# A change to a kernel

A Trainium2 kernel in raw Bass. Each change is traced through the code before it is run; then its result is given, and at the end why.

## The inputs

The reference program's inputs, by name, type and shape:

~~~text
x: float32 [8, 256, 128]
ctx_1024: float32 [8, 1601, 128]
mask_SxS2_fk0: float32 [256, 1601]
g_xattn: float32 [1]
g_ffn: float32 [1]
L0_xattn_Wq: float32 [128, 128]
L0_xattn_bq: float32 [128]
L0_xattn_Wk: float32 [128, 128]
L0_xattn_bk: float32 [128]
L0_xattn_Wv: float32 [128, 128]
L0_xattn_bv: float32 [128]
L0_xattn_Wo: float32 [128, 128]
L0_xattn_bo: float32 [128]
L0_ffn_W_fc: float32 [512, 128]
L0_ffn_b_fc: float32 [512]
L0_ffn_A_fc: float32 [16, 128]
L0_ffn_B_fc: float32 [512, 16]
L0_ffn_W_proj: float32 [128, 512]
L0_ffn_b_proj: float32 [128]
L0_ffn_A_proj: float32 [16, 512]
L0_ffn_B_proj: float32 [128, 16]
~~~

## The kernel

This version passes the check below. Parts that the changes do not touch are left out, as marked.

~~~python
import concourse.bass as bass
from concourse import mybir
from contextlib import ExitStack
def flamingo_block(nc, io):
    fp32, bf16, i32 = mybir.dt.float32, mybir.dt.bfloat16, mybir.dt.int32
    ALU = mybir.AluOpType
    ACT = mybir.ActivationFunctionType
    AX = mybir.AxisListType
    B, S, D = io["x"].shape
    KEYS = io["ctx_1024"].shape[1]
    F = io["L0_ffn_W_fc"].shape[0]
    RANK = io["L0_ffn_A_fc"].shape[0]
    P = 128
    NH, HD = 16, D // 16
    HG = 4
    G = NH // HG
    QT = S // P
    KT = -(-KEYS // P)
    TAIL = KEYS - (KT - 1) * P
    BANK = 512
    HALF = (KEYS + 1) // 2
    PARTS = 3
    K_PART = [0, 1, 2, 0, 1, 0]
    Q_PART = [0, 0, 0, 1, 1, 2]
    TERMS = len(K_PART)
    TR = TERMS * HD
    XR = 2 * PARTS
    KR = XR + TR
    FC = F // P
    TOK = B * S
    QSCALE = float(HD) ** -0.5
    BIG = 3.0e38
# ... lines 33 to 36 left out
    CHUNKS = 2 * QT * HG
# ... lines 38 to 42 left out
    def key_rows(t):
        return P if t < KT - 1 else TAIL
# ... lines 45 to 49 left out
    with ExitStack() as ctx:
        def sb(name, shape, dt):
            return ctx.enter_context(nc.sbuf_tensor(name, shape, dt))
        def sem(name):
            return ctx.enter_context(nc.semaphore(name))
        ps = ctx.enter_context(nc.psum_tensor("ps", [P, 8, BANK], fp32))
        def bank(n):
            return ps[:, n, :]
        k_op = sb("k_op", [P, G * HG * KEYS], bf16)
        q_ops = sb("q_ops", [P, 2, G * HG * S], bf16)
        q1_op = q_ops[:, 0, :].rearrange("p (g h s) -> p g h s", g=G, h=HG)
        q2_op = q_ops[:, 1, :].rearrange("p (g s) -> p g s", g=G)
        v_in = sb("v_in", [P, KT, D], fp32)
        v_op = sb("v_op", [P, G, KT, HG, 32], fp32)
        mask_q = sb("mask_q", [P, QT, KEYS], fp32)
        maskT = sb("maskT", [P, KT, PARTS, S], bf16)
        x_all = sb("x_all", [P, QT + B * QT, D], fp32)
        x_sb = x_all[:, QT:, :]
        work = sb("work", [P, B * G * S], fp32)
        pt = sb("pt", [P, 4, HG * S], fp32)
# ... lines 70 to 76 stand in the diff
        identb = sb("identb", [P, P], bf16)
        ones_m = sb("ones_m", [P, P], bf16)
        ones_f = sb("ones_f", [PARTS, P], fp32)
        gates = sb("gates", [P, 2], fp32)
        tgates = sb("tgates", [P, 2], fp32)
        stat = sb("stat", [P, 2], fp32)
        stat_m = sb("stat_m", [P, 1], fp32)
        flag_t = sb("flag_t", [1, 1], fp32)
        rng = sb("rng", [P, 4], fp32)
# ... lines 86 to 95 left out
        mx_part = sb("mx_part", [P, 2, HG * QT, 2], fp32)
        mx_neg = sb("mx_neg", [P, 2, HG * QT], fp32)
        mx_res = sb("mx_res", [P, 2, HG * QT], fp32)
        mx_bf = sb("mx_bf", [P, 2, HG * QT, PARTS], bf16)
# ... lines 100 to 107 left out
        kv_k = k_op[:, :].rearrange("p (g h k) -> p g h k", g=G, h=HG)
        off = 2 * HG * KEYS
        k_pool = k_op[:, off:off + 2 * PARTS * KEYS].rearrange("p (b a k) -> p b a k", b=2, a=PARTS)
        v_flat = v_op[:, :, :, :, :].rearrange("p g t h c -> p (g t h c)")
        v_out = v_flat[:, 0:2 * KT * D].rearrange("p (b t d) -> p b t d", b=2, t=KT)
        k_res = v_flat[:, 2 * KT * D:2 * KT * D + KEYS]
        ot_flat = work[:, :]
        ctx_in = ot_flat[:, 0:2 * KT * D].rearrange("p (b t d) -> p b t d", b=2, t=KT)
        ctxT = ot_flat[:, 2 * KT * D:2 * KT * D + 2 * KEYS].rearrange("p (b k) -> p b k", b=2)
        pt_flat = pt[:, :, :].rearrange("p n s -> p (n s)")
        k_full = pt_flat[:, 0:2 * KEYS].rearrange("p (b k) -> p b k", b=2)
# ... lines 119 to 121 left out
        q_bf = k_op[:, 0:PARTS * TOK].rearrange("p (a s) -> p a s", a=PARTS)
        q_full = k_op[:, PARTS * TOK:(PARTS + 2) * TOK].bitcast(fp32)
        mT_full = q_ops[:, :, :].rearrange("p a s -> p (a s)")[:, 0:2 * KT * S].bitcast(fp32)
        mask0 = v_in[:, :, :].rearrange("p t d -> p (t d)")[:, 0:KEYS]
# ... lines 126 to 132 stand in the diff
        x_nT = v_flat[:, 2 * QT * D:4 * QT * D].rearrange("p (b s) -> p b s", b=2)
        x_nS = v_flat[:, 4 * QT * D:6 * QT * D].rearrange("p (b t d) -> p b t d", b=2, t=QT)
        hT = pt_flat[:, 0:2 * FC * S].rearrange("p (b c s) -> p b c s", b=2, c=FC)
        o_raw = work[:, 0:2 * S].rearrange("p (b s) -> p b s", b=2)
        o_q = work[:, 2 * S:2 * S + QT * D].rearrange("p (t d) -> p t d", t=QT)
        w0 = 2 * S + QT * D
        oT = work[:, w0:w0 + S]
        w0 = w0 + S
# ... lines 141 to 149 left out
        o_inv = sb("o_inv", [P, QT, HG], fp32)
        inv_s = sb("inv_s", [P, 4], fp32)
        a_fc = sb("a_fc", [RANK, D], fp32)
        bl_fc = sb("bl_fc", [P, FC, RANK], fp32)
        bl_pj = sb("bl_pj", [P, RANK], fp32)
        k_scr = nc.dram_tensor("k_scr", [B, NH, PARTS, HD, KEYS], bf16, kind="Internal").ap()
        q_scr = nc.dram_tensor("q_scr", [NH, PARTS, HD, B * S], bf16, kind="Internal").ap()
        v_scr = nc.dram_tensor("v_scr", [B, KT, P, D], fp32, kind="Internal").ap()
        passed = sem("passed")
        x_loaded = sem("x_loaded")
        proj_loaded = sem("proj_loaded")
        mask_loaded = sem("mask_loaded")
        ffn_loaded = sem("ffn_loaded")
        wo_loaded = sem("wo_loaded")
# ... lines 164 to 170 left out
        xn_ready = sem("xn_ready")
        xnT_ps = sem("xnT_ps")
        xnT_sb = sem("xnT_sb")
        q_ps = sem("q_ps")
        q_ev = sem("q_ev")
        q_split = sem("q_split")
        q_stored = sem("q_stored")
        clamp = sem("clamp")
        mT_hi = sem("mT_hi")
        mT_mid = sem("mT_mid")
        differ_ready = sem("differ_ready")
        q_ops_set = sem("q_ops_set")
        slot_set = sem("slot_set")
# ... lines 184 to 187 left out
        m0_split = sem("m0_split")
# ... lines 189 to 191 left out
        flag_part = sem("flag_part")
# ... lines 193 to 210 left out
        v_stored = [sem(f"v_stored{p}") for p in range(2)]
        ctxT_ps = sem("ctxT_ps")
        ctxT_sb = sem("ctxT_sb")
        k_ps = sem("k_ps")
        k_ev = sem("k_ev")
        v_ps = sem("v_ps")
        v_ev = sem("v_ev")
        k_split = sem("k_split")
        kq_loaded = [sem(f"kq_loaded{g}") for g in range(G)]
# ... lines 220 to 233 left out
        o_norm = sem("o_norm")
        oT_ps = sem("oT_ps")
        oT_ready = sem("oT_ready")
# ... lines 237 to 242 stand in the diff
        xn2_ready = sem("xn2_ready")
        work_set = sem("work_set")
        stage_ready = sem("stage_ready")
# ... lines 246 to 248 left out
        h_sb = sem("h_sb")
        out_ps = sem("out_ps")
        out_ready = sem("out_ready")
# ... lines 252 to 258 stand in the diff
                return CHUNKS * (n + 2 * LEAD) // (2 * KT)
            return range(pos(half), pos(half + 1))
        def tiles(ap, n_):
            return ap[:, QT * n_:QT * (n_ + 1), :] if isinstance(n_, int) else ap[:, bass.ds(QT * n_, QT), :]
        FIRST = CHUNKS * 2 * LEAD // (2 * KT)
        @block.sync
        def _(sp):
            sp.dma_start(x_sb[:, :, :], io["x"].rearrange("b (t p) d -> p (b t) d", p=P)).then_inc(x_loaded, 16)
            for n, w in enumerate(("Wq", "Wk", "Wv")):
# ... lines 268 to 274 stand in the diff
                full = (KT - 1) * P
                sp.dma_start(ctx_in[:, p, 0:KT - 1, :],
                             io["ctx_1024"][b, 0:full, :].rearrange("(t p) d -> p t d", p=P)).then_inc(ctx_loaded[p], 16)
                sp.dma_start(ctx_in[0:TAIL, p, KT - 1, :], io["ctx_1024"][b, full:KEYS, :]).then_inc(ctx_loaded[p], 16)
            def leave(b, p):
                settled(sp, v_ev, TT * (b + 1) + 2)
                sp.dma_start(v_scr[b, 0:KT - 1, :, :].rearrange("t p d -> p t d"), v_out[:, p, 0:KT - 1, :]).then_inc(v_stored[p], 16)
                sp.dma_start(v_scr[b, KT - 1, 0:TAIL, :], v_out[0:TAIL, p, KT - 1, :]).then_inc(v_stored[p], 16)
                settled(sp, k_split, TT * (b + 1) + 8)
                for a in range(PARTS):
                    sp.dma_start(k_scr[b, :, a, :, :], k_pool[:, p, a, :]).then_inc(k_stored[p], 16)
            load_ctx(0, 0)
            sp.dma_start(w_o[:, :], io["L0_xattn_Wo"]).then_inc(wo_loaded, 16)
            sp.dma_start(bo_all[:, :], io["L0_xattn_bo"].rearrange("(a d) -> a d", a=1).to_broadcast([P, D])).then_inc(wo_loaded, 16)
            load_ctx(1, 1)
            sp.wait_ge(consts, 4)
            sp.wait_ge(m0_split, 1)
            for a in range(PARTS):
# ... lines 293 to 304 stand in the diff
                    settled(sp, ctxT_ps, TT * (2 * i + p + 1))
                    load_ctx(2 * i + p + 2, p)
                    leave(2 * i + p, p)
            def first_rows(g):
                sp.dma_start(kv_k[0:XR, g, :, :], ext_sb[:, :].unsqueeze(1).to_broadcast([XR, HG, KEYS])).then_inc(ext_out[g], 16)
            def load_unit(b, g):
                h0 = HG * g
                for r0, np_ in ((0, 3), (3, 2), (5, 1)):
# ... lines 313 to 323 stand in the diff
            sp.wait_ge(ext_flag, 1)
            sp.wait_ge(q_ops_set, 1)
            sp.wait_ge(slot_set, 1)
            sp.wait_ge(q_stored, 16 * PARTS)
            sp.wait_ge(k_stored[0], 48 * 2)
            first_rows(0)
            load_unit(0, 0)
            leave(B - 2, 0)
            first_rows(1)
            load_unit(0, 1)
            leave(B - 1, 1)
            load_v(0)
            for p in range(2):
                sp.wait_ge(k_stored[p], 48 * (B // 2 + 1))
                sp.wait_ge(v_stored[p], 32 * (B // 2 + 1))
            for g in range(2, G):
                sp.wait_ge(slot_set, g)
                first_rows(g)
                load_unit(0, g)
            sp.dma_start(wf_in.rearrange("p (c d) -> p c d", c=FC), io["L0_ffn_W_fc"].rearrange("(c p) d -> p c d", p=P)).then_inc(weights_loaded, 16)
            sp.dma_start(wp_in, io["L0_ffn_W_proj"]).then_inc(weights_loaded, 16)
            sp.dma_start(a_pj, io["L0_ffn_A_proj"]).then_inc(weights_loaded, 16)
            with sp.Fori(1, B) as i:
                for g in range(G):
                    if g == 2:
# ... lines 349 to 351 left out
                    load_unit(i, g)
            def store_out(b, p):
                sp.dma_start(io["out"][b].rearrange("(t p) d -> p t d", p=P), out_sb[:, p, :, :]).then_inc(out_stored[p], 16)
            with sp.Fori(0, B // 2) as i:
# ... lines 356 to 361 left out
        def _(pool):
            n = [0]
            def link(ins):
                n[0] += 1
                ins.then_inc(pool_chain, 1)
                pool.wait_ge(pool_chain, n[0])
            nc.gpsimd.memset(half_neg[:, :], -0.5)
            link(nc.gpsimd.memset(ident[:, :], 0.0))
            link(nc.gpsimd.affine_select(out=ident[:, :], in_=ident[:, :], compare_op=ALU.not_equal, fill=1.0,
                                         base=0, pattern=[[-1, P]], channel_multiplier=1))
            nc.gpsimd.tensor_copy(identb[:, :], ident[:, :]).then_inc(consts, 1)
            link(nc.gpsimd.memset(ones_m[:, :], 0.0))
            nc.gpsimd.memset(ones_m[0:PARTS, :], 1.0).then_inc(consts, 1)
            nc.gpsimd.memset(ones_f[:, :], 1.0).then_inc(consts, 1)
            nc.gpsimd.memset(ext_sb[:, :], 1.0).then_inc(consts, 1)
            nc.gpsimd.memset(x_all[:, 0:QT, :], 0.0).then_inc(work_set, 1)
            pool.wait_ge(ln_ready, 1)
            link(nc.gpsimd.tensor_scalar(ln_var[:, :], ln_var[:, :], 1.0 / D, EPS, ALU.mult, ALU.add))
# ... lines 380 to 405 stand in the diff
            for t0, t1, rows in MT:
                nc.gpsimd.tensor_tensor(maskT[0:rows, t0:t1, 2, :], mT(t0, t1, rows), maskT[0:rows, t0:t1, 1, :], ALU.subtract).then_inc(mT_split, 1)
            pool.wait_ge(mT_split, 4)
            link(nc.gpsimd.memset(q_ops[:, :, :].bitcast(fp32), 0.0))
            nc.gpsimd.memset(q2_op[0:XR, :, :], 1.0).then_inc(q_ops_set, 1)
            for p in range(2):
                pool.wait_ge(v_stored[p], 32 * (B // 2 + 1))
            pool.wait_ge(k_split, TT * B + 8)
            link(nc.gpsimd.memset(v_op[:, :, :, :, :], 0.0))
            nc.gpsimd.memset(v_op[:, :, :, :, HD:HD + 1], 1.0).then_inc(v_op_set, 1)
            nc.gpsimd.memset(work[:, 0:2 * S + QT * D], 1.0).then_inc(work_set, 1)
# ... lines 417 to 421 left out
            def spread_v(b, g):
                src = v_in[:, :, HD * HG * g:HD * HG * (g + 1)].rearrange("p t (h d) -> p t h d", h=HG)
                nc.gpsimd.tensor_copy(v_op[:, g, 0:KT - 1, :, 0:HD], src[:, 0:KT - 1])
                nc.gpsimd.tensor_copy(v_op[0:TAIL, g, KT - 1, :, 0:HD], src[0:TAIL, KT - 1]).then_inc(v_op_ready, 1)
            def split_max(u, par):
# ... lines 427 to 429 left out
                nc.gpsimd.tensor_tensor(mx_res[:, par, :], mx_neg[:, par, :], mx_bf[:, par, :, 0], ALU.subtract).then_inc(mx_split, 1)
# ... lines 431 to 433 left out
                nc.gpsimd.tensor_tensor(mx_bf[:, par, :, 2], mx_res[:, par, :], mx_bf[:, par, :, 1], ALU.subtract).then_inc(mx_split, 1)
            def rstd(n_):
                settled(pool, var2, n_ + 1)
                nc.gpsimd.tensor_scalar(l_var[:, :], l_sum[:, :], 1.0 / D, EPS, ALU.mult, ALU.add).then_inc(rstd2, 1)
# ... lines 438 to 440 left out
                nc.gpsimd.tensor_tensor(xm, xm, b_pj[:, :].unsqueeze(1).to_broadcast([P, QT, D]), ALU.add).then_inc(x_out, 1)
# ... lines 442 to 463 left out
        def _(act):
            act.dma_start(gates[:, 0:1], io["g_xattn"].rearrange("(a d) -> a d", a=1).to_broadcast([P, 1])).then_inc(ffn_loaded, 16)
            act.dma_start(gates[:, 1:2], io["g_ffn"].rearrange("(a d) -> a d", a=1).to_broadcast([P, 1])).then_inc(ffn_loaded, 16)
            act.dma_start(a_fc[:, :], io["L0_ffn_A_fc"]).then_inc(ffn_loaded, 16)
            act.dma_start(bl_fc[:, :, :], io["L0_ffn_B_fc"].rearrange("(c p) r -> p c r", p=P)).then_inc(ffn_loaded, 16)
            act.dma_start(bl_pj[:, :], io["L0_ffn_B_proj"]).then_inc(ffn_loaded, 16)
            act.dma_start(b_fc[:, :], io["L0_ffn_b_fc"].rearrange("(c p) -> p c", p=P),
                          allow_slow_non_contiguous=True).then_inc(ffn_loaded, 16)
            act.dma_start(b_pj[:, :], io["L0_ffn_b_proj"].rearrange("(a d) -> a d", a=1).to_broadcast([P, D])).then_inc(ffn_loaded, 16)
            act.wait_ge(ffn_loaded, 112)
            act.activation(tgates[:, :], gates[:, :], ACT.Tanh).then_inc(tanh_ready, 1)
            for t in range(KT):
                r = key_rows(t)
                act.wait_ge(mT_ps, t + 1)
                act.activation(mT_full[0:r, t * S:(t + 1) * S], bank(6 + t % 2)[0:r, 0:S], ACT.Copy).then_inc(mT_sb, 1)
            for c in range(4):
                act.wait_ge(xnT_ps, c + 1)
                act.activation(xnT[:, c * BANK:(c + 1) * BANK], bank(c), ACT.Copy).then_inc(xnT_sb, 1)
            act.wait_ge(proj_loaded, 96)
            nc.scalar.mul(b_qk[:, 2:3], b_qk[:, 0:1], QSCALE).then_inc(act_chain, 1)
            act.wait_ge(act_chain, 1)
            for c in range(4):
                act.wait_ge(q_ps, c + 1)
                cs = slice(c * BANK, (c + 1) * BANK)
                act.activation(q_full[:, cs], bank(4 + c), ACT.Identity, bias=b_qk[:, 2:3], scale=QSCALE)
                act.activation(q_bf[:, 0, cs], bank(4 + c), ACT.Identity, bias=b_qk[:, 2:3], scale=QSCALE).then_inc(q_ev, 1)
            act.wait_ge(ext_in, 48)
            act.wait_ge(xn_ready, 1)
            def pair(i):
                for p in range(2):
                    b = 2 * i + p
                    def take_ctx(c):
                        m = TT * b + c
                        lo, hi = CH[c]
                        act.wait_ge(v_ps, m + 1)
                        act.wait_ge(ctxT_ps, m + 1)
                        act.activation(ctxT[:, p, lo:hi], bank(c % 2)[:, 0:hi - lo], ACT.Copy).then_inc(ctxT_sb, 1)
                    def take_k(c):
                        m = TT * b + c
                        lo, hi = CH[c]
                        act.wait_ge(k_split, m + 1)
# ... lines 505 to 517 stand in the diff
            for t0, t1, rows in ((0, KT - 1, P), (KT - 1, KT, TAIL)):
                act.activation(maskT[0:rows, t0:t1, 1, :], mT_full[0:rows, t0 * S:t1 * S].rearrange("p (t s) -> p t s", s=S),
                               ACT.Copy).then_inc(mT_mid, 1)
            with act.Fori(B // 4, B // 2) as i:
                pair(i)
            def take_max(u, g):
                act.wait_ge(mxT_ps, u + 1)
                act.activation(q2_op[0:PARTS, g, :], bank(6 + g % 2)[:, :].bitcast(bf16)[0:PARTS, :], ACT.Copy).then_inc(mxT_sb, 1)
            def unit(i, g, last):
                for t in range(KT):
                    step = KT * (G * i + g) + t
                    r = key_rows(t)
                    slot = (KT * g + t) % 4
                    for h in range(2):
# ... lines 532 to 534 left out
                        act.activation(pt[0:r, slot, h * BANK:(h + 1) * BANK], bank(4 + h)[0:r, :], ACT.Exp).then_inc(exp_done, 1)
# ... lines 536 to 538 left out
            with act.Fori(0, B - 1) as i:
# ... lines 540 to 544 left out
            with act.Fori(0, B // 2) as i:
                for p in range(2):
                    for c in range(FC):
                        if c % 2 == 0:
                            act.wait_ge(h_ps, FC // 2 * (2 * i + p) + c // 2 + 1)
                        act.activation(hT[:, p, c, :], bank(2 * p + c // 2)[:, (c % 2) * S:(c % 2 + 1) * S], ACT.Gelu,
                                       bias=b_fc[:, c:c + 1]).then_inc(h_sb, 1)
        @block.vector
        def _(dve):
            n = [0]
            def link(ins):
                n[0] += 1
                ins.then_inc(dve_chain, 1)
                dve.wait_ge(dve_chain, n[0])
            for s_, d_ in ((ctxT_sb, 2), (k_ev, 2), (v_ps, 8), (v_ev, 2), (k_split, 8), (pv_done, 4), (o_done, 4),
                           (k_stored[0], 48), (k_stored[1], 48), (v_stored[0], 32), (v_stored[1], 32), (out_stored[0], 16), (out_stored[1], 16),
                           (o_norm, 1), (out_ready, 1)):
                dve.sem_inc(s_, d_)
            def bc(ap):
                return ap.unsqueeze(2).to_broadcast([P, B * QT, D])
            dve.wait_ge(x_loaded, 16)
            link(nc.vector.reduce_sum(ln_sum[:, :], x_sb[:, :, :], AX.X))
            link(nc.vector.tensor_scalar(ln_mean[:, :], ln_sum[:, :], 1.0 / D, None, ALU.mult))
            link(nc.vector.tensor_tensor(qn[:, :, :], x_sb[:, :, :], bc(ln_mean[:, :]), ALU.subtract))
            link(nc.vector.tensor_tensor(qsq[:, :, :], qn[:, :, :], qn[:, :, :], ALU.mult))
            nc.vector.reduce_sum(ln_var[:, :], qsq[:, :, :], AX.X).then_inc(ln_ready, 1)
            dve.wait_ge(mask_loaded, 32)
# ... lines 572 to 578 stand in the diff
            nc.vector.tensor_tensor(m0_parts[0:1, 2 * KEYS:3 * KEYS], m0_res[0:1, :], m0_parts[0:1, KEYS:2 * KEYS], ALU.subtract).then_inc(m0_split, 1)
            link(nc.vector.reduce_max(rng[:, 2:3], mask0[:, :], AX.X))
            link(nc.vector.tensor_scalar(rng[:, 3:4], rng[:, 2:3], PLAIN_TOP, None, ALU.is_gt))
            link(nc.vector.tensor_scalar(rng[:, 2:3], rng[:, 2:3], -PLAIN_TOP, None, ALU.is_lt))
            dve.wait_ge(mT_sb, KT)
# ... lines 584 to 604 stand in the diff
                        dve.wait_ge(k_ev, m + 1 + 2)
                        nc.vector.tensor_tensor(k_res[:, lo:hi], k_full[:, p, lo:hi], k_pool[:, p, 0, lo:hi], ALU.subtract).then_inc(ksub, 1)
                        dve.wait_ge(ksub, 2 * m + 1)
# ... lines 608 to 629 stand in the diff
                lo = half * HALF
                width = min(HALF, KEYS - lo)
                pos = CHUNKS * u + c
                two = ps[:, 2 * half:2 * half + 2, :].rearrange("p a n -> p (a n)")
                settled(dve, s1_ready, pos + 1)
                nc.vector.tensor_tensor_reduce(out=two[:, 0:width], in0=two[:, 0:width],
                                               in1=mask_q[:, qh % QT, lo:lo + width], scale=1.0, scalar=-3.4e38,
                                               op0=ALU.add, op1=ALU.max,
                                               accum_out=mx_part[:, g % 2, qh, half:half + 1]).then_inc(s1_done, 1)
                if c == CHUNKS - 1:
                    dve.wait_ge(s1_done, pos + 1)
                    nc.vector.tensor_reduce(mx_neg[:, g % 2, :], mx_part[:, g % 2, :, :], AX.X, ALU.max,
                                            negate=True).then_inc(mx_ready, 1)
            def normalise(u, slot):
                turned = bank(6 + slot % 2)[:, S:2 * S].rearrange("p (t j r) -> p t j r", t=QT, j=HG)
                dve.wait_ge(o_norm, u + 1)
                settled(dve, o_turned, u + 1)
                nc.vector.reciprocal(o_inv[:, :, :], turned[:, :, :, HD]).then_inc(inv_ready, 1)
                dve.wait_ge(inv_ready, u + 1)
                nc.vector.tensor_tensor(o_q[:, :, HG * HD * slot:HG * HD * (slot + 1)].rearrange("p t (j d) -> p t j d", j=HG),
                                        turned[:, :, :, 0:HD], o_inv[:, :, :].unsqueeze(3).to_broadcast([P, QT, HG, HD]),
                                        ALU.mult).then_inc(o_norm, 1)
            def take_oT(n_):
                dve.wait_ge(oT_ps, n_ + 1)
                nc.vector.tensor_copy(oT, bank(7)[:, 0:S]).then_inc(oT_ready, 1)
            def take_y(n_):
                dve.wait_ge(y_ps, n_ + 1)
                nc.vector.scalar_tensor_tensor(out=tiles(x_all, n_), in0=bank(7)[:, S:S + QT * D].rearrange("p (t d) -> p t d", t=QT),
                                               scalar=tgates[:, 0:1], in1=tiles(x_all, n_),
                                               op0=ALU.mult, op1=ALU.add).then_inc(mid_ready, 1)
            def norm_step(n_, k):
                xm = tiles(x_all, n_)
                if k == 0:
                    settled(dve, mid_ready, n_ + 1)
                    nc.vector.reduce_sum(l_mean[:, :], xm, AX.X).then_inc(ln2, 1)
                elif k == 1:
                    dve.wait_ge(ln2, 4 * n_ + 1)
                    nc.vector.tensor_scalar(l_mean[:, :], l_mean[:, :], 1.0 / D, None, ALU.mult).then_inc(ln2, 1)
                elif k == 2:
                    dve.wait_ge(ln2, 4 * n_ + 2)
                    nc.vector.tensor_tensor(x_c, xm, l_mean[:, :].unsqueeze(2).to_broadcast([P, QT, D]), ALU.subtract).then_inc(ln2, 1)
                elif k == 3:
                    dve.wait_ge(ln2, 4 * n_ + 3)
                    nc.vector.tensor_tensor(x_q, x_c, x_c, ALU.mult).then_inc(ln2, 1)
                elif k == 4:
                    dve.wait_ge(ln2, 4 * n_ + 4)
                    nc.vector.reduce_sum(l_sum[:, :], x_q, AX.X).then_inc(var2, 1)
                else:
                    dve.wait_ge(rstd2, 2 * n_ + 2)
                    nc.vector.tensor_tensor(tiles(x_n, n_), x_c, l_rstd[:, :].unsqueeze(2).to_broadcast([P, QT, D]),
                                            ALU.mult).then_inc(xn2_ready, 1)
# ... lines 681 to 684 left out
            def take_x(b, p=None):
                p = b % 2 if p is None else p
                dve.wait_ge(xT2_ps, b + 1)
                nc.vector.tensor_copy(x_nT[:, p, :], bank(6)[:, 0:S]).then_inc(xT2_sb, 1)
            def finish(b, p=None, i=0):
# ... lines 690 to 694 left out
                nc.vector.scalar_tensor_tensor(out=out_sb[:, p, :, :], in0=bank(4 + p)[:, 0:QT * D].rearrange("p (t d) -> p t d", t=QT),
                                               scalar=tgates[:, 1:2], in1=tiles(x_all, b + 1),
                                               op0=ALU.mult, op1=ALU.add).then_inc(out_ready, 1)
            def quantise(k, w, r_):
# ... lines 699 to 702 left out
                nc.vector.tensor_tensor(r_, wf_b, w, ALU.add).then_inc(wq_ready, 1)
                dve.wait_ge(wq_ready, 1 + k)
            def prepare(t):
                if t == PREPARE:
                    dve.wait_ge(weights_loaded, 48)
                    link(nc.vector.tensor_reduce(stat[:, 0:1], wf_in, AX.X, ALU.max, apply_absolute_value=True))
                    nc.vector.tensor_reduce(stat[:, 1:2], wp_in, AX.X, ALU.max, apply_absolute_value=True).then_inc(stat_ready, 1)
                if t == PREPARE + 1:
                    dve.wait_ge(lora_ps, 1)
                    nc.vector.tensor_scalar(blT_fc, bank(0)[0:RANK, :], 2.0, None, ALU.mult).then_inc(lora_sb, 1)
                    dve.wait_ge(lora_ps, 2)
                    nc.vector.tensor_scalar(blT_pj[:, :], bank(1)[0:RANK, 0:D], 2.0, None, ALU.mult).then_inc(lora_sb, 1)
                    dve.wait_ge(stat_ps, 1)
                    link(nc.vector.reduce_max(stat_t[:, :], bank(2)[0:2, 0:P], AX.X))
                    nc.vector.tensor_scalar(stat_d[:, :], ident[0:2, 0:2], stat_t[:, 0:1], None, ALU.mult).then_inc(stat_diag, 1)
# ... lines 718 to 735 left out
            def unit(i, g, last):
# ... lines 737 to 753 left out
                nc.vector.tensor_copy(o_raw[:, g % 2, :], bank(6 + g % 2)[:, 0:S]).then_inc(o_done, 1)
# ... lines 755 to 772 left out
            with dve.Fori(0, B // 2 - 2) as i:
# ... lines 774 to 782 left out
        def _(pe):
            pe.wait_ge(consts, 4)
            pe.wait_ge(clamp, 1)
            for t in range(KT):
# ... lines 787 to 789 left out
                for k in range(QT):
                    m = nc.tensor.transpose(bank(6 + t % 2)[0:r, k * P:(k + 1) * P], mask_q[:, k, t * P:t * P + r], ident[:, :])
                m.then_inc(mT_ps, 1)
            pe.wait_ge(xn_ready, 1)
# ... lines 794 to 796 left out
                m.then_inc(xnT_ps, 1)
            pe.wait_ge(proj_loaded, 96)
            pe.wait_ge(mT_sb, KT)
# ... lines 800 to 805 stand in the diff
                    def turn(c):
                        pe.wait_ge(ctxT_sb, TT * b + c + 1)
                        for t in range(4 * c, min(4 * c + 4, KT)):
                            r = key_rows(t)
                            m = nc.tensor.transpose(bank(c % 2)[:, (t % 4) * P:(t % 4) * P + r], ctx_in[0:r, p, t, :], ident[0:r, 0:r])
                        m.then_inc(ctxT_ps, 1)
                    def project(c):
                        n_ = TT * b + c
                        lo, hi = CH[c]
                        pe.wait_ge(ctxT_sb, n_ + 1 + 2)
                        pe.wait_ge(k_ev, n_ + 1)
                        nc.tensor.matmul(bank(2 + c % 2)[:, 0:hi - lo], w_qkv[:, 1, :], ctxT[:, p, lo:hi],
                                         start=True, stop=True).then_inc(k_ps, 1)
                        pe.wait_ge(v_ev, n_ + 1)
                        for t in range(4 * c, min(4 * c + 4, KT)):
                            r = key_rows(t)
                            m = nc.tensor.matmul(bank(4 + c % 2)[0:r, (t % 4) * D:(t % 4 + 1) * D],
                                                 ctxT[:, p, t * P:t * P + r], w_qkv[:, 2, :], start=True, stop=True)
                        m.then_inc(v_ps, 1)
                    pe.wait_ge(ctx_loaded[p], 32 * (i + 1))
                    turn(0)
                    for c in range(TT):
                        if c + 1 < TT:
                            turn(c + 1)
                        if isinstance(i, int) and i == 0 and p == 0 and c == 0:
# ... lines 831 to 844 stand in the diff
            def chunk(i, g, c):
                u = G * i + g
                slot = g % G
                qh, half = c // 2, c % 2
                h, qt = qh // QT, qh % QT
                lo = half * HALF
                width = min(HALF, KEYS - lo)
                pos = CHUNKS * u + c
                if c == 0:
                    pe.wait_ge(kq_loaded[slot], UNIT_LOADS * (i + g // G + 1))
                    pe.wait_ge(ext_out[slot], 16)
                if not (isinstance(i, int) and pos < 2):
                    pe.wait_ge(s1_done, pos - 1)
                for k, (a, z) in enumerate(cuts(width)):
                    m = nc.tensor.matmul(ps[:, 2 * half + k, 0:z - a], q1_op[:, slot, h, qt * P:(qt + 1) * P],
                                         kv_k[:, slot, h, lo + a:lo + z], start=True, stop=True)
                m.then_inc(s1_ready, 1)
            def turn_max(u, slot, batch):
                pe.wait_ge(mx_split, 4 * (u + 1))
                pe.wait_ge(o_norm, u + 1)
                if slot == 1:
                    pe.wait_ge(mid_ready, batch + 1)
                rows = bank(6 + slot % 2)[:, :].bitcast(bf16)
                for j in range(HG * QT):
                    m = nc.tensor.transpose(rows[0:PARTS, j * P:(j + 1) * P], mx_bf[:, slot % 2, j, :], identb[:, :])
                m.then_inc(mxT_ps, 1)
            def sweep2(i, g, t, arm):
                slot = g % G
# ... lines 873 to 876 left out
                for k in range(2):
# ... lines 878 to 880 left out
                    if arm == "general":
                        for a in range(PARTS):
                            nc.tensor.matmul(out.rearrange("p (h s) -> p h s", h=2), identb[0:r, 0:r],
                                             maskT[0:r, t, a, :].unsqueeze(1).to_broadcast([r, 2, S]),
                                             start=(a == 0), stop=False)
                    for h in range(2 * k, 2 * k + 2):
                        m = nc.tensor.matmul(out[:, (h % 2) * S:(h % 2 + 1) * S], kv_k[:, slot, h, t * P:t * P + r],
# ... lines 888 to 983 left out
            def unit(i, g, last, arm):
# ... lines 985 to 990 left out
                for t in range(KT):
# ... lines 992 to 1002 left out
                    if t == MX_STEP and not final:
                        turn_max(G * i + g + 1, (g + 1) % G, i)
# ... lines 1005 to 1008 left out
            def either(body):
                with pe.If(general != 0):
                    body("general")
# ... lines 1012 to 1024 stand in the diff
            either(lambda arm: [unit(B - 1, g, True, arm) for g in range(G)])
            turn_o(B * G, 1)
            widen(1)
            turn_back(B)
# ... lines 1029 to 1032 left out
            with pe.Fori(0, B // 2 - 2) as i:
# ... lines 1034 to 1043 left out
_INS = ['x', 'ctx_1024', 'mask_SxS2_fk0', 'g_xattn', 'g_ffn', 'L0_xattn_Wq', 'L0_xattn_bq', 'L0_xattn_Wk', 'L0_xattn_bk',
        'L0_xattn_Wv', 'L0_xattn_bv', 'L0_xattn_Wo', 'L0_xattn_bo', 'L0_ffn_W_fc', 'L0_ffn_b_fc', 'L0_ffn_A_fc',
        'L0_ffn_B_fc', 'L0_ffn_W_proj', 'L0_ffn_b_proj', 'L0_ffn_A_proj', 'L0_ffn_B_proj']
def kernel(**inputs):
# ... lines 1048 to 1052 left out
    arrays, io = {}, {}
    for name in _INS:
        a = _np.ascontiguousarray(inputs[name])
        arrays[f"in_{name}"] = a
        io[name] = nc.dram_tensor(f"in_{name}", a.shape, _mybir.dt.from_np(a.dtype), kind="ExternalInput").ap()
    shape = arrays["in_x"].shape
    io["out"] = nc.dram_tensor("out_0", shape, _mybir.dt.float32, kind="ExternalOutput").ap()
# ... lines 1060 to 1062 left out
~~~

## The check

Each version is built for the chip and then run in the instruction-level simulator with its race detector on. The run must end, and the outputs must be finite and agree with the reference within bounds. A version can fail by a data race, a semaphore race, a deadlock, NaN or inf, wrong values, a read of memory that it has not written, or a refusal by the build. The simulator fills memory that was never written with NaN and refuses most reads of bytes that still belong to an earlier tile.

## Change 1, to the kernel above

~~~diff
--- before.py
+++ after.py
@@ -70,7 +70,7 @@
         ext_sb = sb("ext_sb", [XR, KEYS], bf16)
         w_qkv = sb("w_qkv", [P, 3, D], fp32)
         b_qk = sb("b_qk", [P, 3], fp32)
-        bv_all = sb("bv_all", [P, D], fp32)
+        bv_col = sb("bv_col", [P, 1], fp32)
         w_o = sb("w_o", [P, D], fp32)
         bo_all = sb("bo_all", [P, D], fp32)
         ident = sb("ident", [P, P], fp32)
@@ -126,7 +126,7 @@
         m0_off = off + PARTS * KEYS
         m0_parts = k_op[:, m0_off:m0_off + PARTS * KEYS]
         differ1 = ot_flat[:, 2 * KT * D + 2 * KEYS:2 * KT * D + 3 * KEYS]
-        m0_res = differ1
+        m0_res = k_op[:, off:off + 2 * KEYS].bitcast(fp32)
         differ0 = v_flat[:, 2 * KT * D + KEYS:2 * KT * D + 2 * KEYS]
         slots = k_op[:, :].bitcast(fp32).rearrange("p (g k) -> p g k", g=G)
         out_sb = v_flat[:, 0:2 * QT * D].rearrange("p (b t d) -> p b t d", b=2, t=QT)
@@ -237,6 +237,8 @@
         y_ps = sem("y_ps")
         mid_ready = sem("mid_ready")
         bo_ready = sem("bo_ready")
+        bvo_ps = sem("bvo_ps")
+        bvo_ready = sem("bvo_ready")
         ln2 = sem("ln2")
         var2 = sem("var2")
         rstd2 = sem("rstd2")
@@ -252,7 +254,7 @@
         out_stored = [sem(f"out_stored{p}") for p in range(2)]
         block = ctx.enter_context(nc.Block())
         TT = (KT + 3) // 4
-        UNIT_LOADS = 16 * (PARTS + 2 * TERMS)
+        UNIT_LOADS = 16 * (PARTS + 2 * PARTS)
         CH = cuts(KEYS)
         def chunks_ahead(half):
             def pos(n):
@@ -268,7 +270,7 @@
                 sp.dma_start(w_qkv[:, n, :], io["L0_xattn_" + w]).then_inc(proj_loaded, 16)
             sp.dma_start(b_qk[:, 0:1], io["L0_xattn_bq"].rearrange("(d a) -> d a", a=1)).then_inc(proj_loaded, 16)
             sp.dma_start(b_qk[:, 1:2], io["L0_xattn_bk"].rearrange("(d a) -> d a", a=1)).then_inc(proj_loaded, 16)
-            sp.dma_start(bv_all[:, :], io["L0_xattn_bv"].rearrange("(a d) -> a d", a=1).to_broadcast([P, D])).then_inc(proj_loaded, 16)
+            sp.dma_start(bv_col[:, :], io["L0_xattn_bv"].rearrange("(d a) -> d a", a=1)).then_inc(proj_loaded, 16)
             sp.dma_start(mask_q[:, :, :], io["mask_SxS2_fk0"].rearrange("(t p) k -> p t k", p=P)).then_inc(mask_loaded, 16)
             sp.dma_start(mask0[:, :], io["mask_SxS2_fk0"][0:1, :].to_broadcast([P, KEYS])).then_inc(mask_loaded, 16)
             def load_ctx(b, p):
@@ -293,12 +295,12 @@
                 sp.dma_start(ext_sb[PARTS + a:PARTS + a + 1, :], m0_parts[0:1, a * KEYS:(a + 1) * KEYS]).then_inc(ext_in, 16)
             sp.wait_ge(ctxT_ps, TT)
             load_ctx(2, 0)
+            leave(0, 0)
+            sp.wait_ge(ctxT_ps, 2 * TT)
+            load_ctx(3, 1)
             sp.wait_ge(q_split, 3)
             for a in range(PARTS):
                 sp.dma_start(q_scr[:, a, :, :], q_bf[:, a, :]).then_inc(q_stored, 16)
-            leave(0, 0)
-            sp.wait_ge(ctxT_ps, 2 * TT)
-            load_ctx(3, 1)
             leave(1, 1)
             with sp.Fori(1, B // 2 - 1) as i:
                 for p in range(2):
@@ -313,11 +315,10 @@
                     sp.dma_start(kv_k[XR + HD * r0:XR + HD * (r0 + np_), g, :, :],
                                  k_scr[b, h0:h0 + HG, 0:np_, :, :].rearrange("h a d k -> (a d) h k")).then_inc(kq_loaded[g], 16)
                 for a, r0, reps in ((0, 0, 3), (1, 3, 2), (2, 5, 1)):
-                    for n in range(r0, r0 + reps):
-                        src = q_scr[h0:h0 + HG, a, :, bass.ds(b * S, S)].rearrange("h d s -> d h s")
-                        rows = slice(XR + HD * n, XR + HD * (n + 1))
-                        sp.dma_start(q1_op[rows, g, :, :], src).then_inc(kq_loaded[g], 16)
-                        sp.dma_start(q2_op[rows, g, :].rearrange("r (h s) -> r h s", h=HG), src).then_inc(kq_loaded[g], 16)
+                    src = q_scr[h0:h0 + HG, a, :, bass.ds(b * S, S)].rearrange("h d s -> d h s").unsqueeze(0).to_broadcast([reps, HD, HG, S])
+                    rows = slice(XR + HD * r0, XR + HD * (r0 + reps))
+                    sp.dma_start(q1_op[rows, g, :, :].rearrange("(r d) h s -> r d h s", r=reps), src).then_inc(kq_loaded[g], 16)
+                    sp.dma_start(q2_op[rows, g, :].rearrange("(r d) (h s) -> r d h s", r=reps, h=HG), src).then_inc(kq_loaded[g], 16)
             def load_v(b):
                 sp.dma_start(v_in[:, 0:KT - 1, :], v_scr[b, 0:KT - 1, :, :].rearrange("t p d -> p t d")).then_inc(v_loaded, 16)
                 sp.dma_start(v_in[0:TAIL, KT - 1, :], v_scr[b, KT - 1, 0:TAIL, :]).then_inc(v_loaded, 16)
@@ -380,26 +381,25 @@
             nc.gpsimd.tensor_tensor(ln_rstd[:, :], ln_var[:, :], half_neg[:, :], ALU.pow).then_inc(rstd_ready, 1)
             pool.wait_ge(tanh_ready, 1)
             link(nc.gpsimd.tensor_scalar(b_pj[:, :], b_pj[:, :], tgates[:, 1:2], None, ALU.mult))
-            pool.wait_ge(wo_loaded, 32)
-            link(nc.gpsimd.tensor_scalar(bo_all[:, :], bo_all[:, :], tgates[:, 0:1], None, ALU.mult))
-            pool.wait_ge(xn_ready, 1)
-            nc.gpsimd.tensor_tensor(x_sb[:, :, :], x_sb[:, :, :], bo_all[:, :].unsqueeze(1).to_broadcast([P, B * QT, D]),
-                                    ALU.add).then_inc(bo_ready, 1)
+            pool.wait_ge(clamp, 2)
+            nc.gpsimd.tensor_tensor(differ0, mask_q[:, 0, :], mask0[:, :], ALU.subtract).then_inc(differ_ready, 1)
+            nc.gpsimd.tensor_tensor(differ1, mask_q[:, 1, :], mask0[:, :], ALU.subtract).then_inc(differ_ready, 1)
             pool.wait_ge(q_ev, 4)
             nc.gpsimd.tensor_tensor(q_full[:, :], q_full[:, :], q_bf[:, 0, :], ALU.subtract).then_inc(q_split, 1)
             pool.wait_ge(q_split, 1)
             nc.gpsimd.tensor_copy(q_bf[:, 1, :], q_full[:, :]).then_inc(q_split, 1)
             pool.wait_ge(q_split, 2)
             nc.gpsimd.tensor_tensor(q_bf[:, 2, :], q_full[:, :], q_bf[:, 1, :], ALU.subtract).then_inc(q_split, 1)
-            pool.wait_ge(m0_split, 1)
-            nc.gpsimd.tensor_tensor(differ0, mask_q[:, 0, :], mask0[:, :], ALU.subtract).then_inc(differ_ready, 1)
-            nc.gpsimd.tensor_tensor(differ1, mask_q[:, 1, :], mask0[:, :], ALU.subtract).then_inc(differ_ready, 1)
             MT = ((0, KT - 1, P), (KT - 1, KT, TAIL))
             def mT(t0, t1, rows):
                 return mT_full[0:rows, t0 * S:t1 * S].rearrange("p (t s) -> p t s", s=S)
             pool.wait_ge(mT_hi, 2)
             for t0, t1, rows in MT:
                 nc.gpsimd.tensor_tensor(mT(t0, t1, rows), mT(t0, t1, rows), maskT[0:rows, t0:t1, 0, :], ALU.subtract).then_inc(mT_split, 1)
+            pool.wait_ge(bvo_ready, 1)
+            link(nc.gpsimd.tensor_scalar(bo_all[:, :], bo_all[:, :], tgates[:, 0:1], None, ALU.mult))
+            nc.gpsimd.tensor_tensor(x_sb[:, :, :], x_sb[:, :, :], bo_all[:, :].unsqueeze(1).to_broadcast([P, B * QT, D]),
+                                    ALU.add).then_inc(bo_ready, 1)
             pool.wait_ge(q_stored, 16 * PARTS)
             nc.gpsimd.memset(slots[:, 0:2, :], 0.0).then_inc(slot_set, 1)
             pool.wait_ge(mT_mid, 2)
@@ -505,13 +505,22 @@
                         act.wait_ge(k_ps, m + 1)
                         act.activation(k_full[:, p, lo:hi], bank(2 + c % 2)[:, 0:hi - lo], ACT.Identity, bias=b_qk[:, 1:2])
                         act.activation(k_pool[:, p, 0, lo:hi], bank(2 + c % 2)[:, 0:hi - lo], ACT.Identity, bias=b_qk[:, 1:2]).then_inc(k_ev, 1)
+                    def take_v(c):
+                        m = TT * b + c
+                        nt = min(4, KT - 4 * c)
+                        rows = P if nt == 4 else TAIL
+                        act.wait_ge(v_ps, m + 1 + 8)
+                        act.activation(v_out[0:rows, p, 4 * c:4 * c + nt, :],
+                                       bank(4 + c % 2)[0:rows, 0:nt * D].rearrange("p (t d) -> p t d", d=D), ACT.Copy).then_inc(v_ev, 1)
                     take_ctx(0)
                     for c in range(TT):
                         if c + 1 < TT:
                             take_ctx(c + 1)
                         if c == 0:
                             act.wait_ge(k_stored[p], 48 * (i + 1))
+                            act.wait_ge(v_stored[p], 32 * (i + 1))
                         take_k(c)
+                        take_v(c)
             with act.Fori(0, B // 4) as i:
                 pair(i)
             act.wait_ge(mT_split, 2)
@@ -572,7 +581,8 @@
             nc.vector.tensor_scalar(mask_q[:, :, :], mask_q[:, :, :], -BIG, BIG, ALU.max, ALU.min).then_inc(clamp, 1)
             dve.wait_ge(rstd_ready, 1)
             nc.vector.tensor_tensor(qn[:, :, :], qn[:, :, :], bc(ln_rstd[:, :]), ALU.mult).then_inc(xn_ready, 1)
-            link(nc.vector.tensor_scalar(mask0[:, :], mask0[:, :], -BIG, BIG, ALU.max, ALU.min))
+            nc.vector.tensor_scalar(mask0[:, :], mask0[:, :], -BIG, BIG, ALU.max, ALU.min).then_inc(clamp, 1)
+            dve.wait_ge(clamp, 2)
             link(nc.vector.tensor_copy(m0_parts[0:1, 0:KEYS], mask0[0:1, :]))
             link(nc.vector.tensor_tensor(m0_res[0:1, :], mask0[0:1, :], m0_parts[0:1, 0:KEYS], ALU.subtract))
             link(nc.vector.tensor_copy(m0_parts[0:1, KEYS:2 * KEYS], m0_res[0:1, :]))
@@ -584,21 +594,20 @@
             for t0, t1, rows in ((0, KT - 1, P), (KT - 1, KT, TAIL)):
                 nc.vector.tensor_copy(maskT[0:rows, t0:t1, 0, :],
                                       mT_full[0:rows, t0 * S:t1 * S].rearrange("p (t s) -> p t s", s=S)).then_inc(mT_hi, 1)
+            dve.wait_ge(differ_ready, 2)
+            nc.vector.tensor_reduce(rng[:, 0:1], differ0, AX.X, ALU.max, apply_absolute_value=True)
+            link(nc.vector.tensor_reduce(rng[:, 1:2], differ1, AX.X, ALU.max, apply_absolute_value=True))
+            link(nc.vector.tensor_scalar(rng[:, 0:2], rng[:, 0:2], 0.0, None, ALU.is_gt))
+            nc.vector.tensor_reduce(stat_m[:, :], rng[:, :], AX.X, ALU.max).then_inc(flag_part, 1)
+            dve.wait_ge(bvo_ps, 1)
+            nc.vector.tensor_tensor(bo_all[:, :], bank(6)[:, 0:D], bo_all[:, :], ALU.add).then_inc(bvo_ready, 1)
             ksub = sem("ksub")
             dve.wait_ge(ext_in, 48)
             def pair(i):
                 for p in range(2):
                     b = 2 * i + p
-                    dve.wait_ge(v_stored[p], 32 * (i + 1))
                     for c in range(TT):
                         m = TT * b + c
-                        dve.wait_ge(v_ps, m + 1 + 8)
-                        nt = min(4, KT - 4 * c)
-                        rows = P if nt == 4 else TAIL
-                        nc.vector.tensor_tensor(v_out[0:rows, p, 4 * c:4 * c + nt, :],
-                                                bank(4 + c % 2)[0:rows, 0:nt * D].rearrange("p (t d) -> p t d", d=D),
-                                                bv_all[0:rows, :].unsqueeze(1).to_broadcast([rows, nt, D]),
-                                                ALU.add).then_inc(v_ev, 1)
                         lo, hi = CH[c]
                         if c == 0:
                             dve.wait_ge(k_stored[p], 48 * (i + 1))
@@ -608,22 +617,17 @@
                         nc.vector.tensor_copy(k_pool[:, p, 1, lo:hi], k_res[:, lo:hi]).then_inc(ksub, 1)
                         dve.wait_ge(ksub, 2 * m + 2)
                         nc.vector.tensor_tensor(k_pool[:, p, 2, lo:hi], k_res[:, lo:hi], k_pool[:, p, 1, lo:hi], ALU.subtract).then_inc(k_split, 1)
-            with dve.Fori(0, B // 4) as i:
-                pair(i)
-            dve.wait_ge(differ_ready, 2)
-            nc.vector.tensor_reduce(rng[:, 0:1], differ0, AX.X, ALU.max, apply_absolute_value=True)
-            link(nc.vector.tensor_reduce(rng[:, 1:2], differ1, AX.X, ALU.max, apply_absolute_value=True))
-            link(nc.vector.tensor_scalar(rng[:, 0:2], rng[:, 0:2], 0.0, None, ALU.is_gt))
-            nc.vector.tensor_reduce(stat_m[:, :], rng[:, :], AX.X, ALU.max).then_inc(flag_part, 1)
-            pair(B // 4)
+            pair(0)
             dve.wait_ge(flag_ps, 1)
             nc.vector.reduce_max(flag_t[:, :], bank(6)[0:1, 0:P], AX.X).then_inc(flag_row, 1)
             dve.wait_ge(flag_row, 1)
             nc.vector.tensor_copy(general_i[:, :], flag_t[:, :]).then_inc(flag_ready, 1)
+            pair(1)
             dve.wait_ge(flag_ps, 2)
             link(nc.vector.tensor_scalar(plain[:, :], bank(6)[:, 0:1], -1.0, 1.0, ALU.mult, ALU.add))
             nc.vector.tensor_scalar(ext_sb[:, :], ext_sb[:, :], plain[0:XR, 0:1], None, ALU.mult).then_inc(ext_flag, 1)
-            pair(B // 2 - 1)
+            with dve.Fori(2, B // 2) as i:
+                pair(i)
             def chunk(i, g, c):
                 u = G * i + g
                 qh, half = c // 2, c % 2
@@ -800,6 +804,9 @@
             for c in range(4):
                 pe.wait_ge(xnT_sb, c + 1)
                 nc.tensor.matmul(bank(4 + c), w_qkv[:, 0, :], xnT[:, c * BANK:(c + 1) * BANK], start=True, stop=True).then_inc(q_ps, 1)
+            pe.wait_ge(q_ev, 3)
+            pe.wait_ge(wo_loaded, 32)
+            nc.tensor.matmul(bank(6)[:, 0:D], bv_col[:, 0:1].to_broadcast([P, P]), w_o[:, :], start=True, stop=True).then_inc(bvo_ps, 1)
             def pair(i):
                 for p in range(2):
                     b = 2 * i + p
@@ -831,14 +838,14 @@
                             pe.wait_ge(q_ev, 4)
                         project(c)
             pair(0)
-            with pe.Fori(1, B // 4) as i:
-                pair(i)
             pe.wait_ge(flag_part, 1)
+            pe.wait_ge(bvo_ready, 1)
             nc.tensor.transpose(bank(6)[0:1, 0:P], stat_m[:, :], ident[:, :]).then_inc(flag_ps, 1)
-            pair(B // 4)
+            pair(1)
             pe.wait_ge(flag_row, 1)
             nc.tensor.matmul(bank(6)[:, 0:1], ones_f[0:1, :], flag_t[:, :], start=True, stop=True).then_inc(flag_ps, 1)
-            pair(B // 2 - 1)
+            with pe.Fori(2, B // 2) as i:
+                pair(i)
             pe.wait_ge(flag_ready, 1)
             pe.wait_ge(ext_flag, 1)
             general = pe.value_load(general_i[0:1, 0:1], min_val=0, max_val=1)
@@ -1012,13 +1019,14 @@
                 with pe.Else():
                     body("plain")
             pe.wait_ge(wo_loaded, 32)
-            pe.wait_ge(work_set, 2)
             pe.wait_ge(mT_split, 4)
             for c in range(CHUNKS):
                 chunk(0, 0, c)
             for c in range(FIRST):
                 chunk(0, 1, c)
-            turn_max(0, 0, 0)
+                if c == 2:
+                    turn_max(0, 0, 0)
+            pe.wait_ge(work_set, 2)
             either(lambda arm: sweep2(0, 0, 0, arm))
             with pe.Fori(0, B - 1) as i:
                 either(lambda arm: [unit(i, g, False, arm) for g in range(G)])
~~~

### Trace

1. Hunks in order.
 - `bv_all` becomes `bv_col` [P,1].
 - `m0_res` moves from `differ1` into `k_op[:, off:off+2*KEYS]`.
 - Semaphores `bvo_ps` and `bvo_ready` are added.
 - `UNIT_LOADS` becomes 16*(3+6).
 - SP loads `bv_col`, and `leave(0,0)` and `load_ctx(3,1)` go before the q stores.
 - Six q copies per operand become three with a repeat dimension.
 - Pool does `differ0/1` first and the bo work after `bvo_ready`.
 - ACT gains `take_v` (banks 4, 5, `v_ev`) and a `v_stored` wait.
 - DVE gives `clamp` a second increment, loses the v copies, reduces `differ` early, adds bank 6 into `bo_all`, and reorders its pairs.
 - PE adds a bias matmul into bank 6 and moves the flag steps.
 - `turn_max(0,0,0)` goes after chunk c == 2, and `work_set` is waited for later.

2. Shapes. Four q chunks of 512 give TOK = 2048. The preset `v_ps` of 8 against `act.wait_ge(v_ps, m + 1)` on a buffer reused after 2*TT chunks gives TT = 4. With `rows = P if nt == 4 else TAIL`, KT is 13 (or 16), so KEYS exceeds 1536. S = 256 and B = 8 are taken, with D = 128 and HD = 8. There are 4 pairs.

3. Does the new `m0_res` hit live bytes? `off` = 8*KEYS is above 12288, and `q_full` ends at element 10240. `m0_parts` starts at off + 3*KEYS, while `m0_res` ends at off + 2*KEYS. The byte start 16*KEYS divides by 4. ACT writes `k_pool[:,0]` there only after `act.wait_ge(ext_in, 48)`. Those DMAs follow `sp.wait_ge(m0_split, 1)`, which the last reader of `m0_res` raises. No clash.

4. Is Pool's early `differ` safe? `pool.wait_ge(clamp, 2)` covers both clamps, which DVE, a strict FIFO, finishes in order. `differ1` no longer holds `m0_res`, so the `m0_split` wait is not needed. `ctx_in` and `ctxT` end before `differ1`, and `v_out` and `k_res` end before `differ0`. The definitions of `qn`, `qsq` and `xnT` are left out, so an alias with them cannot be checked. DVE reads after `differ_ready` 2.

5. Bias algebra. Softmax rows sum to 1, so bv adds bv@Wo to the projection. `matmul(bank(6)[:, 0:D], bv_col broadcast [P,P], w_o)` gives sum_k bv[k]*Wo[k,n] on all 128 rows. DVE adds bo, and Pool multiplies by `tgates[:,0:1]` and adds to x, so the gate covers both. PE waited for `proj_loaded` 96 and `wo_loaded` 32. Both operands are fp32 in SBUF, and the output is 128 columns in one bank. The Trainium skill does not say that a zero step is illegal in a stationary operand.

6. Bank 6. The q chunk c = 2 used it. `pe.wait_ge(q_ev, 3)` follows ACT's second read of that bank. The flag transpose waits for `bvo_ready`, the next matmul for `flag_row`. As the Trainium skill's PSUM page warns, two engines must not meet on one bank and quadrant. Here ACT may still read bank 7 while DVE reads bank 6, and those are different banks.

7. The removed `xn_ready` wait on Pool. The x_sb update now waits for `bvo_ready`, which DVE raises long after its linked reads of `x_sb`. Pool's `wo_loaded` wait is carried by PE's wait through `bvo_ps`. No printed line waits for `bo_ready`.

8. ACT evacuates v. For b=0, c=0 it waits `v_ps` ≥ 9, real chunk 0. PE wrote it after `v_ev` ≥ 1, met by the preset 2. For c=2 PE waits `v_ev` ≥ 3, so chunk 0 is copied. For b=7, c=3, m=31, ACT waits `v_ps` ≥ 40 and PE waited `v_ev` ≥ 32, chunk 29. ACT's order is `take_ctx(c+1)`, `take_k(c)`, `take_v(c)`. PE's is turn(c+1), then k and v of c, so no cycle forms. `v_out` reuse: `v_stored[p]` ≥ 32 is preset, ≥ 64 needs both stores of b=0. The tail writes TAIL rows, and SP stores TAIL rows. `v_ev` now mixes DVE's preset with ACT's increments. ACT's first follows PE's wait on the preset, so it is ordered.

9. Can the new start order lock? DVE waits `differ_ready` 2. Pool needs `tanh_ready` and `clamp` 2, both earlier. DVE waits `bvo_ps`; PE needs `q_ev` 3, which ACT gives without DVE's pairs. Pool waits `mT_hi` 2, raised before DVE's differ wait. PE runs pair(0) on presets, then needs `flag_part` and `bvo_ready`, both before DVE's pair(0). DVE then waits `flag_ps` 1, raised before PE's pair(1), and `flag_ps` 2 after pair(1) on both. ACT's `mT_split` 2 comes from Pool before `bvo_ready` and `q_stored`. Pairs 0, 1, then Fori(2,4) make four on each engine.

10. SP. `leave(0,0)` needs b=0 from ACT and DVE. `ctxT_ps` 8 needs b=1, whose context was already loaded. The q stores then need `q_split` 3, independent of SP. Only Pool's later memsets need `q_stored`. b=2 waits for `k_stored[0]` ≥ 96, given by `leave(0,0)`. That makes progress.

11. Loads per unit: 3 for k, 3 q1 and 3 q2, so 9*16 = 144, equal to the constant. Rows: reps 3, 2, 1 from r0 0, 3, 5 cover 48 rows as in `Q_PART`. The destination `"(r d) h s -> r d h s"` has r stepping 8 partitions and d stepping one. The Trainium skill's DMA page says that an SBUF-side pattern whose later dimension steps whole partitions builds and runs but mis-addresses on silicon, with an exemption for shape-register walks. Does that break this check? The page says it builds, which argues against a refusal. The run is in a simulator, and nothing printed shows whether it decodes flat partition*row indexing. Under flat indexing r*8+d gives rows 0..23 in order, the intended ones. This stays an open risk, and would show as wrong values or stale reads.

12. Start of attention. `turn_max(0,0,0)` waits `mx_split` 4, from unit 0's 16 chunks, all issued before. It runs only if FIRST ≥ 3; FIRST = 16*2*LEAD//26, so LEAD ≥ 3 (2 would give 2). LEAD is left out. Bank 6's flag data has been read, as `ext_flag` was waited for. `work_set` 2 still precedes the first `sweep2`; the transposes write PSUM from `mx_bf`, not `work`.

13. Weighing. No printed line shows a race, a cycle or a count error. The riskiest access is the repeated q load. Its element order matches its rows, and its completion is closed by `kq_loaded` against 144, leaving the partition-step rule as doubt. Next is LEAD's unseen value, then the unseen aliases. The forecast is a pass, with wrong values as the likeliest alternative.

Verdict before the run: it passes the check (chance of passing: 68 in 100).

### Result

The version was refused by the build.

~~~text
AssertionError: Cannot rearrange SBTensorHandle or PSumTensorHandle across different partitions
  line 1068, in kernel: flamingo_block(nc, io)
  line 266, in flamingo_block: @block.sync
  line 331, in _: load_unit(0, 0)
  line 320, in load_unit: sp.dma_start(q1_op[rows, g, :, :].rearrange("(r d) h s -> r d h s", r=reps), src).then_inc(kq_loaded[g], 16)
~~~

## Trying a fix

Step 11 stopped at the right line but expected it to build. The message rejects `q1_op[rows, g, :, :].rearrange("(r d) h s -> r d h s", r=reps)`: it splits the SBUF partition axis into `r` and `d`. The first `load_unit(0, 0)` reaches it; the `q2_op` line below makes the same split. The change added both so that one DMA could repeat a q part over `reps` blocks of HD rows. The repair here keeps the partition axis whole and still fills 3, 2 and 1 blocks per DMA. On the source, `r` steps 0 and `d` steps `B * S`, so they cannot merge into one step. Storing q in DRAM once per entry of `Q_PART` makes `(a d)` mergeable, as the k load already does; `q_stored` then counts TERMS stores.

~~~diff
--- before.py
+++ after.py
@@ -154,5 +154,5 @@
         bl_pj = sb("bl_pj", [P, RANK], fp32)
         k_scr = nc.dram_tensor("k_scr", [B, NH, PARTS, HD, KEYS], bf16, kind="Internal").ap()
-        q_scr = nc.dram_tensor("q_scr", [NH, PARTS, HD, B * S], bf16, kind="Internal").ap()
+        q_scr = nc.dram_tensor("q_scr", [NH, TERMS, HD, B * S], bf16, kind="Internal").ap()
         v_scr = nc.dram_tensor("v_scr", [B, KT, P, D], fp32, kind="Internal").ap()
         passed = sem("passed")
@@ -300,6 +300,6 @@
             load_ctx(3, 1)
             sp.wait_ge(q_split, 3)
-            for a in range(PARTS):
-                sp.dma_start(q_scr[:, a, :, :], q_bf[:, a, :]).then_inc(q_stored, 16)
+            for n, a in enumerate(Q_PART):
+                sp.dma_start(q_scr[:, n, :, :], q_bf[:, a, :]).then_inc(q_stored, 16)
             leave(1, 1)
             with sp.Fori(1, B // 2 - 1) as i:
@@ -315,9 +315,9 @@
                     sp.dma_start(kv_k[XR + HD * r0:XR + HD * (r0 + np_), g, :, :],
                                  k_scr[b, h0:h0 + HG, 0:np_, :, :].rearrange("h a d k -> (a d) h k")).then_inc(kq_loaded[g], 16)
-                for a, r0, reps in ((0, 0, 3), (1, 3, 2), (2, 5, 1)):
-                    src = q_scr[h0:h0 + HG, a, :, bass.ds(b * S, S)].rearrange("h d s -> d h s").unsqueeze(0).to_broadcast([reps, HD, HG, S])
+                for r0, reps in ((0, 3), (3, 2), (5, 1)):
+                    src = q_scr[h0:h0 + HG, r0:r0 + reps, :, bass.ds(b * S, S)].rearrange("h a d s -> (a d) h s")
                     rows = slice(XR + HD * r0, XR + HD * (r0 + reps))
-                    sp.dma_start(q1_op[rows, g, :, :].rearrange("(r d) h s -> r d h s", r=reps), src).then_inc(kq_loaded[g], 16)
-                    sp.dma_start(q2_op[rows, g, :].rearrange("(r d) (h s) -> r d h s", r=reps, h=HG), src).then_inc(kq_loaded[g], 16)
+                    sp.dma_start(q1_op[rows, g, :, :], src).then_inc(kq_loaded[g], 16)
+                    sp.dma_start(q2_op[rows, g, :].rearrange("r (h s) -> r h s", h=HG), src).then_inc(kq_loaded[g], 16)
             def load_v(b):
                 sp.dma_start(v_in[:, 0:KT - 1, :], v_scr[b, 0:KT - 1, :, :].rearrange("t p d -> p t d")).then_inc(v_loaded, 16)
@@ -326,5 +326,5 @@
             sp.wait_ge(q_ops_set, 1)
             sp.wait_ge(slot_set, 1)
-            sp.wait_ge(q_stored, 16 * PARTS)
+            sp.wait_ge(q_stored, 16 * TERMS)
             sp.wait_ge(k_stored[0], 48 * 2)
             first_rows(0)
@@ -401,5 +401,5 @@
             nc.gpsimd.tensor_tensor(x_sb[:, :, :], x_sb[:, :, :], bo_all[:, :].unsqueeze(1).to_broadcast([P, B * QT, D]),
                                     ALU.add).then_inc(bo_ready, 1)
-            pool.wait_ge(q_stored, 16 * PARTS)
+            pool.wait_ge(q_stored, 16 * TERMS)
             nc.gpsimd.memset(slots[:, 0:2, :], 0.0).then_inc(slot_set, 1)
             pool.wait_ge(mT_mid, 2)
~~~

Both destinations keep their partition axis, and the source has the k load's three-dimensional form. Six loads of q and three of k still give 144 on `kq_loaded`. Six stores give 96 on `q_stored`, which both printed waiters now require; a waiter in a left-out line would be short. The larger doubt is what the refusal hid: the broadcast `bv_col` operand, the early `differ0` and `differ1` writes against unseen aliases, and LEAD. A pass is somewhat likelier. Chance of passing: 66 in 100.

The patched version failed with a data race.

~~~text
PsumBankConflict: PSUM bank conflict (core 0): PE WRITE(ps) and the earlier Activation READ(ps) both use PSUM bank 2, partitions 0-31, and nothing orders them: the earlier instruction is Activation instruction #160 and engine PE is only synchronized with Activation instructions through #158. Two engines may not access one 2048-byte PSUM bank within the same 32-partition quadrant at the same time, reads included and whether or not their bytes overlap (here partitions 0-127 on Activation and 0-127 on PE): the bank is one single-ported RAM per partition and the hardware does not arbitrate. On trn2 the NEFF runs to completion and NRT reports TRAINIUM_NC_ERROR_TYPE_PSUM_COLLISION (NRT_EXEC_COMPLETED_WITH_ERR, code 1004), a colliding read can return corrupted data and a colliding Activation or DVE write is mostly dropped; measured for every pairing of a PE write, an Activation read or write and a DVE read or write in one block, clean across quadrants and across banks. Order the two with a semaphore wait, or put them on different banks. (neuron-cc's scheduler fences such pairs, in a pass co
~~~

### A second try, on top of the first

The refusal of the first try is gone; a PSUM conflict that it hid now shows. PE writes bank 2 while an ACT read of it, #160, is unordered; the message is cut after that. ACT reads banks 2 and 3 in `take_k`. PE's last `project(3)` waits for `k_ev` only up to chunk 1 of its batch, so the reads of chunks 2 and 3 stay open. Then `chunk(0, 0, 1)` has half = 1 and writes banks 2 and 3, with no `s1_done` wait at pos 1. Earlier, `work_set` 2 closed this: Pool raises it after `k_split` TT * B + 8, which follows every `k_ev`. The change moved that wait past the chunks. The repair here counts ACT's last reads: `k_ev` at TT * B + 2, its preset included.

~~~diff
--- before.py
+++ after.py
@@ -1021,4 +1021,5 @@
             pe.wait_ge(wo_loaded, 32)
             pe.wait_ge(mT_split, 4)
+            pe.wait_ge(k_ev, TT * B + 2)
             for c in range(CHUNKS):
                 chunk(0, 0, c)
~~~

`k_ev` reaches TT * B + 2 only after ACT's last read of banks 2 and 3, and none of those steps needs an attention chunk, so no lock follows. Banks 0 and 1 are closed by `ctxT_sb`. ACT's reads of banks 4 and 5 precede the `v_stored` counts behind `work_set` 2, which still comes before the first `sweep2`. Values, LEAD and aliases in left-out lines remain the doubts, since the run stopped at the conflict; a pass is likelier. Chance of passing: 73 in 100.

The patched version passed the check.

The patched version passes the check; it was not run on a chip. It cures both faults: six q loads per unit stay, at the price of three more stores to `q_scr`. The `k_ev` wait stands ahead of `chunk(0, 0, 0)`, which uses banks 0 and 1, so it holds that chunk too; a wait at c == 1 would do. LEAD and the left-out aliases were not tested alone.

## Why change 1 failed

The message's rule decides the first fault: a `rearrange` of an `SBTensorHandle` or `PSumTensorHandle`, here `q1_op`, may not spread the partition axis over two dimensions. The Trainium skill's DMA page agrees with it: the DGE takes the partition of an SBUF-side pattern from dim 0 only, except in a destination walked through a shape register. Before the change each q load filled one block of HD rows, with that axis whole.

The second fault falls under the rule of the Trainium skill's PSUM page: two engines may not access one bank and quadrant at the same time, so a writer on another engine must be ordered after the last reader, directly or through other waits. Before the change `work_set` 2, waited for ahead of the first chunk, gave that order indirectly.

On a chip. The build refuses this version, so no program exists and nothing reaches a chip.

The trace in hindsight. Step 11 found the place and misjudged it. It cited the DMA page, then wrote "The page says it builds, which argues against a refusal", and asked whether a simulator would decode flat indexing. The page's account of one partition-stepping view was taken as evidence that this builder accepts this `rearrange`. The builder refuses the access, and by the page it would mis-address on the chip, so rows that come out as "the intended ones" under flat indexing were no ground for a pass.

The printed code gave a hint. Other SBUF rearranges such as `"p (g h k) -> p g h k"` and the old `"r (h s) -> r h s"` leave the first axis whole, and `"h a d k -> (a d) h k"` merges axes only on DRAM. Step 13 named this access the riskiest, yet held wrong values to be the likeliest alternative. The recount of 144 is right but beside the point. Step 10's "Only Pool's later memsets need `q_stored`" overlooks SP's own `sp.wait_ge(q_stored, 16 * PARTS)`, which plays no part in either fault.

Step 12 missed the second fault. It asked of the moved `work_set` wait only whether it still came before `sweep2` and whether `work` was read. It did not ask what else the wait ordered, and step 13 then found that no printed line shows a race. The run of the first try showed one, and the `k_ev` wait of the patched version closes it.

To carry over. When a change merges several DMAs into one, check whether a `rearrange` on the SBUF side splits the partition axis; do the repeat or regrouping on the DRAM side or keep separate DMAs, and do not read a page's "builds and runs" as the builder's consent. When a wait is moved later, list every order that it carried indirectly, PSUM banks included, beyond the tensor it is named for.
